# A change to a kernel

A Trainium2 kernel in raw Bass. Each change is traced through the code before it is run; then its result is given, and at the end why.

## The inputs

From the reference program:

~~~python
kernel_name = 'mk_adj_resnorm_d1_adj_r2_91486c'
_drawn_inputs = setup_inputs
def setup_inputs(seed: int=0):
    np.random.seed(seed)
    _w = jnp.asarray
    def _rec_inputs():
        import jax
        import jax.numpy as jnp
        _gk = jax.random.key(seed)
        x = -0.0005207 + 1.001 * jax.random.normal(jax.random.fold_in(_gk, 1), (4096, 128), jnp.float32)
        _w = (1.0 + jnp.arange(4096, dtype=jnp.float32)) ** (-0.5)
        _w = _w / _w.mean()
        _pij = jnp.clip(0.000976562 * _w[:, None] * _w[None, :], 0.0, 1.0)
        _a = jax.random.uniform(jax.random.fold_in(_gk, 2), (4096, 4096)) < _pij
        _a = jnp.logical_or(_a, jnp.eye(4096, dtype=bool))
        _af = _a.astype(jnp.float32)
        _af = _af * jax.random.uniform(jax.random.fold_in(_gk, 3), (4096, 4096), jnp.float32, 0.05, 1)
        adj = _af
        return (x, adj)
    x, adj = _rec_inputs()
    def _L0_gnn_setup():
        import jax, jax.numpy as jnp
        import numpy as np
        N = 4096
        D = 128
        L = 3
        def _cxin_conv(x, a, eps, W, b):
            ax = a @ x
            h = ax + (1.0 + eps[0]) * ax
            for i in range(L):
                h = jax.nn.relu(h @ W[i].T + b[i])
            return h
        key = jax.random.key(seed)
        ks = jax.random.split(key, 8)
        s = 1.0 / np.sqrt(D)
        return {'x1': jax.random.normal(ks[0], (N, D), jnp.float32), 'x2': jax.random.normal(ks[1], (N, D), jnp.float32), 'G1': jax.random.uniform(ks[2], (N, N), jnp.float32), 'G2': jax.random.uniform(ks[3], (N, N), jnp.float32), 'eps1': jnp.zeros((1,), jnp.float32), 'eps2': jnp.zeros((1,), jnp.float32), 'W1': jax.random.normal(ks[4], (L, D, D), jnp.float32) * s, 'b1': jnp.zeros((L, D), jnp.float32), 'W2': jax.random.normal(ks[5], (L, D, D), jnp.float32) * s, 'b2': jnp.zeros((L, D), jnp.float32), 'Wm': jax.random.normal(ks[6], (D, 2 * D), jnp.float32) * (1.0 / np.sqrt(2 * D)), 'bm': jnp.zeros((D,), jnp.float32)}
    _L0_gnn_all = _L0_gnn_setup()
    _L0_gnn_in = {k: v for k, v in _L0_gnn_all.items() if k in ('x2', 'eps1', 'eps2', 'W1', 'b1', 'W2', 'b2', 'Wm', 'bm')}
    del _L0_gnn_all
    return {'x': x, 'adj': adj, 'L0_gnn_x2': _L0_gnn_in['x2'], 'L0_gnn_eps1': _L0_gnn_in['eps1'], 'L0_gnn_eps2': _L0_gnn_in['eps2'], 'L0_gnn_W1': _L0_gnn_in['W1'], 'L0_gnn_b1': _L0_gnn_in['b1'], 'L0_gnn_W2': _L0_gnn_in['W2'], 'L0_gnn_b2': _L0_gnn_in['b2'], 'L0_gnn_Wm': _L0_gnn_in['Wm'], 'L0_gnn_bm': _L0_gnn_in['bm']}
def setup_inputs(seed=0):
    import zlib
    import numpy as np
    out = dict(_drawn_inputs(seed))
    spreads = {'L0_gnn_b1': (0.0, 0.1), 'L0_gnn_b2': (0.0, 0.1), 'L0_gnn_bm': (0.0, 0.1)}
    factors = {}
    for name, (base, spread) in spreads.items():
        noise = np.random.default_rng([zlib.crc32(name.encode()), seed]).standard_normal(out[name].shape)
        drawn = base * np.exp(spread * noise) if base else spread * noise
        out[name] = jnp.asarray(drawn.astype(out[name].dtype))
    for name, factor in factors.items():
        out[name] = (out[name] * factor).astype(out[name].dtype)
    return out
~~~

## The kernel

This version passes the check below. Lines that stand in the diff are not repeated here, as marked.

~~~python
from contextlib import ExitStack
import concourse.bass as bass
from concourse import mybir
ALU = mybir.AluOpType
ACT = mybir.ActivationFunctionType
F32 = mybir.dt.float32
F32R = mybir.dt.float32r
P = 128
BRANCHES = 2
LN_EPS = 1e-5
def gnn_resnorm_kernel(nc: bass.Bass, adj_tiles, x1, x2, eps, w_in_out, bias_cols, bm, out):
    CHUNKS, UNITS, _, KU, C = adj_tiles.shape
    N, D = x1.shape
    LAYERS = bias_cols.shape[2]
# ... lines 15 to 47 stand in the diff
        ln_eps = sb("ln_eps", [P, 1])
        bm_rows = sb("bm_rows", [P, Q, D])
# ... lines 50 to 70 stand in the diff
        w_hi_ready = sem("w_hi_ready")
        w_lo_ready = sem("w_lo_ready")
        small_loaded = sem("small_loaded")
        scale_ready = sem("scale_ready")
# ... lines 75 to 87 stand in the diff
        std_ready = sem("std_ready")
# ... lines 89 to 332 stand in the diff
    import concourse.bacc as bacc
    from concourse.bass_utils import run_bass_kernel_spmd
    N, D = x.shape
    C, KU = 512, 2
    chunks, q, units = N // C, C // P, N // (P * KU)
    adj_tiles = np.asarray(adj).reshape(chunks, P, q, P, units, KU).transpose(0, 4, 3, 5, 2, 1)
    adj_tiles = adj_tiles.reshape(chunks, units, P, KU, C)
    w_layers = np.concatenate([np.asarray(L0_gnn_W1), np.asarray(L0_gnn_W2)]).transpose(2, 0, 1)
    w_merge = np.asarray(L0_gnn_Wm).reshape(D, 2, D).transpose(2, 1, 0)
    arrays = {
        "adj_tiles": adj_tiles,
        "x1": np.asarray(x),
        "x2": np.asarray(L0_gnn_x2),
        "eps": np.concatenate([np.asarray(L0_gnn_eps1), np.asarray(L0_gnn_eps2)]),
        "w_in_out": np.concatenate([w_layers, w_merge], axis=1),
        "bias_cols": np.stack([np.asarray(L0_gnn_b1), np.asarray(L0_gnn_b2)]).transpose(2, 0, 1),
        "bm": np.asarray(L0_gnn_bm),
    }
    arrays = {name: np.ascontiguousarray(a) for name, a in arrays.items()}
    nc = bacc.Bacc("TRN2", target_bir_lowering=False, num_devices=1)
    args = [nc.dram_tensor(name, a.shape, mybir.dt.from_np(a.dtype), kind="ExternalInput").ap()
            for name, a in arrays.items()]
    args.append(nc.dram_tensor("out", (N, D), F32, kind="ExternalOutput").ap())
    gnn_resnorm_kernel(nc, *args)
    return run_bass_kernel_spmd(nc, [arrays], core_ids=[0]).results[0]["out"]
~~~

## The check

Each version is built for the chip and then run in the instruction-level simulator with its race detector on. The run must end, and the outputs must be finite and agree with the reference within bounds. A version can fail by a data race, a semaphore race, a deadlock, NaN or inf, wrong values, a read of memory that it has not written, or a refusal by the build. The simulator fills memory that was never written with NaN and refuses most reads of bytes that still belong to an earlier tile.

## Change 1, to the kernel above

~~~diff
--- before.py
+++ after.py
@@ -15,33 +15,39 @@
     KT = N // P
     GU = 2
     GROUPS = UNITS // GU
-    GK = GU * KU
     RING = 8
     AHEAD = RING // GU
     Q = C // P
     NW = BRANCHES * LAYERS + BRANCHES
-    XRING = 2
+    XRING = 4
+    SPLITS = LAYERS + 1
+    LAST = CHUNKS - 1
     assert D == P and UNITS % RING == 0 and C * 4 == 2048
-    x_pieces = [x.rearrange("(p k) d -> p k d", p=P) for x in (x1, x2)]
-    rows = "(c m q) d -> c m (q d)"
+    WHOLE = slice(0, C)
+    LEFT, RIGHT = slice(0, C // 2), slice(C // 2, C)
+    BR0, BR1, BR1_RIGHT = range(3)
+    branch = [0, 1, 1]
+    x_units = [x.rearrange("(p k) d -> p k d", p=P) for x in (x1, x2)]
+    rows = "(c m q) d -> c m q d"
     x_rows = x1.rearrange(rows, c=CHUNKS, q=Q)
     out_rows = out.rearrange(rows, c=CHUNKS, q=Q)
     with ExitStack() as ctx:
         def sb(name, shape, dt=F32):
             return ctx.enter_context(nc.sbuf_tensor(name, shape, dt))
-        def psum(name):
-            return ctx.enter_context(nc.psum_tensor(name, [P, C], F32))
+        def psum(name, shape):
+            return ctx.enter_context(nc.psum_tensor(name, shape, F32))
         def sem(name):
             return ctx.enter_context(nc.semaphore(name))
+        def sems(name, n):
+            return [sem(f"{name}{i}") for i in range(n)]
         adj_raw = sb("adj_raw", [P, RING, KU * C])
         adj_hi = sb("adj_hi", [P, RING, KU * C], F32R)
         adj_lo = sb("adj_lo", [P, RING, KU * C], F32R)
-        x_raw = sb("x_raw", [P, XRING, BRANCHES, GK, D])
+        x_raw = sb("x_raw", [P, XRING, BRANCHES, KU, D])
         x_hi = sb("x_hi", [P, BRANCHES, KT, D], F32R)
         x_lo = sb("x_lo", [P, BRANCHES, KT, D], F32R)
         w_raw = sb("w_raw", [P, NW, D])
-        w_hi = sb("w_hi", [P, NW, D], F32R)
-        w_lo = sb("w_lo", [P, NW, D], F32R)
+        w_split = sb("w_split", [P, NW, 2, D], F32R)
         bias = sb("bias", [P, BRANCHES, LAYERS])
         eps_raw = sb("eps_raw", [P, BRANCHES])
         scale = sb("scale", [P, BRANCHES])
@@ -50,21 +56,21 @@
         h = sb("h", [P, BRANCHES, C])
         h_hi = sb("h_hi", [P, BRANCHES, C], F32R)
         h_lo = sb("h_lo", [P, BRANCHES, C], F32R)
-        resid = sb("resid", [P, C])
-        y = sb("y", [P, C])
-        normed = sb("normed", [P, C])
+        resid = sb("resid", [P, Q, D])
+        y = sb("y", [P, Q, D])
+        normed = sb("normed", [P, Q, D])
         stats = sb("stats", [P, Q, 6])
         mean_var = sb("mean_var", [P, Q, 2])
         std = sb("std", [P, Q])
         rstd = sb("rstd", [P, Q])
-        agg = [psum(f"agg{b}") for b in range(BRANCHES)]
-        layer = [psum(f"layer{b}") for b in range(BRANCHES)]
-        merged = psum("merged")
-        adj_loaded = [sem(f"adj_loaded{s}") for s in range(RING)]
+        agg = [psum(f"agg{s}", [P, C]) for s in range(3)]
+        layer = [psum(f"layer{s}", [P, C]) for s in range(3)]
+        merged = psum("merged", [P, Q, 2, D])
+        adj_loaded = sems("adj_loaded", RING)
         adj_hi_ready = sem("adj_hi_ready")
         adj_lo_ready = sem("adj_lo_ready")
         group_done = sem("group_done")
-        x_loaded = [sem(f"x_loaded{s}") for s in range(XRING)]
+        x_loaded = sems("x_loaded", XRING)
         x_hi_ready = sem("x_hi_ready")
         x_lo_ready = sem("x_lo_ready")
         w_loaded = sem("w_loaded")
@@ -75,13 +81,15 @@
         ln_eps_ready = sem("ln_eps_ready")
         bm_loaded = sem("bm_loaded")
         agg0_done = sem("agg0_done")
-        layer_done = [sem(f"layer_done{b}") for b in range(BRANCHES)]
-        h_ready = [sem(f"h_ready{b}") for b in range(BRANCHES)]
-        h_hi_ready = [sem(f"h_hi_ready{b}") for b in range(BRANCHES)]
-        h_lo_ready = [sem(f"h_lo_ready{b}") for b in range(BRANCHES)]
+        agg1_last_done = sems("agg1_last_done", 2)
+        layer_done = sems("layer_done", 3)
+        h_ready = sems("h_ready", 3)
+        h_hi_ready = sems("h_hi_ready", 3)
+        h_lo_ready = sems("h_lo_ready", 3)
         merge_done = sem("merge_done")
         resid_loaded = sem("resid_loaded")
         resid_ready = sem("resid_ready")
+        y_part_ready = sem("y_part_ready")
         y_ready = sem("y_ready")
         stats_ready = sem("stats_ready")
         mean_var_ready = sem("mean_var_ready")
@@ -89,244 +97,361 @@
         rstd_ready = sem("rstd_ready")
         normed_ready = sem("normed_ready")
         stored = sem("stored")
-        SPLITS = LAYERS + 1
+        stored_last = sems("stored_last", 2)
+        def first(c):
+            return isinstance(c, int) and c == 0
+        def count(s, c, per_chunk, k):
+            return k if s == BR1_RIGHT else c * per_chunk + k
+        def halves(c):
+            if isinstance(c, int) and c == LAST:
+                return [(BR0, WHOLE), (BR1, LEFT), (BR1_RIGHT, RIGHT)]
+            return [(BR0, WHOLE), (BR1, WHOLE)]
         block = ctx.enter_context(nc.Block())
         @block.sync
         def _(sp):
             def load_unit(c, u):
-                if not (isinstance(c, int) and c == 0 and u < RING):
+                if not (first(c) and u < RING):
                     sp.wait_ge(adj_lo_ready, c * UNITS + (u - RING + 1))
                 sp.dma_start(adj_raw[:, u % RING, :],
                              adj_tiles[bass.ds(c, 1), u].rearrange("a p k i -> p (a k i)")
                              ).then_inc(adj_loaded[u % RING], 16)
-            def load_x(g):
-                if g >= XRING:
-                    sp.wait_ge(x_lo_ready, g - XRING + 1)
+            def load_x(u):
+                if u >= XRING:
+                    sp.wait_ge(x_lo_ready, u - XRING + 1)
                 for b in range(BRANCHES):
-                    sp.dma_start(x_raw[:, g % XRING, b], x_pieces[b][:, g * GK:(g + 1) * GK, :]
-                                 ).then_inc(x_loaded[g % XRING], 16)
-            for g in range(GROUPS):
-                load_x(g)
-                for u in range(g * GU, (g + 1) * GU):
-                    load_unit(0, u)
+                    sp.dma_start(x_raw[:, u % XRING, b], x_units[b][:, u * KU:(u + 1) * KU, :]
+                                 ).then_inc(x_loaded[u % XRING], 16)
+            for u in range(UNITS):
+                load_x(u)
+                load_unit(0, u)
+                if u == AHEAD:
+                    sp.dma_start(w_raw[:, :, :], w_in_out).then_inc(w_loaded, 16)
+                    sp.dma_start(bias[:, :, :], bias_cols).then_inc(small_loaded, 16)
+                    sp.dma_start(eps_raw[:, :], eps.rearrange("(a b) -> a b", a=1).to_broadcast([P, BRANCHES])
+                                 ).then_inc(small_loaded, 16)
+                    sp.dma_start(bm_rows[:, :, :],
+                                 bm.rearrange("(a q d) -> a q d", a=1, q=1).to_broadcast([P, Q, D])
+                                 ).then_inc(bm_loaded, 16)
             with sp.Fori(1, CHUNKS) as c:
                 for u in range(UNITS):
                     load_unit(c, u)
+            for half in range(2):
+                at = slice(half * Q // 2, (half + 1) * Q // 2)
+                sp.wait_ge(normed_ready, LAST * Q + at.stop)
+                sp.dma_start(out_rows[LAST][:, at, :], normed[:, at, :]).then_inc(stored_last[half], 16)
+            for half in range(2):
+                sp.wait_ge(stored_last[half], 16)
         @block.gpsimd
         def _(pool):
-            pool.dma_start(bm_rows[:, :, :], bm.rearrange("(a q d) -> a q d", a=1, q=1).to_broadcast([P, Q, D])
-                           ).then_inc(bm_loaded, 16)
-            pool.wait_ge(bm_loaded, 16)
             def residual(c):
-                pool.dma_start(resid[:, :], x_rows[bass.ds(c, 1)].rearrange("a m n -> (a m) n")
+                pool.dma_start(resid[:, :, :], x_rows[bass.ds(c, 1)].rearrange("a m q d -> (a m) q d")
                                ).then_inc(resid_loaded, 16)
                 pool.wait_ge(resid_loaded, c * 16 + 16)
-                nc.gpsimd.tensor_tensor(resid[:, :], resid[:, :], bm_rows[:, :, :].rearrange("p q d -> p (q d)"),
+                nc.gpsimd.tensor_tensor(resid[:, :, :], resid[:, :, :], bm_rows[:, :, :],
                                         ALU.add).then_inc(resid_ready, 1)
             def store(c):
                 pool.wait_ge(normed_ready, (c + 1) * Q)
-                pool.dma_start(out_rows[bass.ds(c, 1)].rearrange("a m n -> (a m) n"), normed[:, :]
+                pool.dma_start(out_rows[bass.ds(c, 1)].rearrange("a m q d -> (a m) q d"), normed[:, :, :]
                                ).then_inc(stored, 16)
+            pool.wait_ge(bm_loaded, 16)
             residual(0)
             with pool.Fori(1, CHUNKS) as c:
+                pool.wait_ge(y_part_ready, c)
+                residual(c)
                 store(c - 1)
-                pool.wait_ge(y_ready, c)
-                residual(c)
-            store(CHUNKS - 1)
-            pool.wait_ge(stored, 16 * CHUNKS)
+            pool.wait_ge(stored, 16 * LAST)
         @block.scalar
         def _(act):
-            def split_x(g):
-                act.wait_ge(x_loaded[g % XRING], 16 * BRANCHES * (g // XRING + 1))
-                nc.scalar.activation(x_hi[:, :, g * GK:(g + 1) * GK, :], x_raw[:, g % XRING], ACT.Copy
+            def split_x(u):
+                act.wait_ge(x_loaded[u % XRING], 16 * BRANCHES * (u // XRING + 1))
+                nc.scalar.activation(x_hi[:, :, u * KU:(u + 1) * KU, :], x_raw[:, u % XRING], ACT.Copy
                                      ).then_inc(x_hi_ready, 1)
+            def split_unit(c, u):
+                act.wait_ge(adj_loaded[u % RING], c * (16 * UNITS // RING) + 16 * (u // RING + 1))
+                nc.scalar.activation(adj_hi[:, u % RING, :], adj_raw[:, u % RING, :], ACT.Copy
+                                     ).then_inc(adj_hi_ready, 1)
             def split_group(c, g):
-                if not (isinstance(c, int) and c == 0 and g < AHEAD):
+                if not (first(c) and g < AHEAD):
                     act.wait_ge(group_done, c * GROUPS + (g - AHEAD + 1))
                 for u in range(g * GU, (g + 1) * GU):
-                    act.wait_ge(adj_loaded[u % RING], c * (16 * UNITS // RING) + 16 * (u // RING + 1))
-                    nc.scalar.activation(adj_hi[:, u % RING, :], adj_raw[:, u % RING, :], ACT.Copy
-                                         ).then_inc(adj_hi_ready, 1)
-            def split_agg(c):
-                for b in range(BRANCHES):
-                    if b == 0:
-                        act.wait_ge(agg0_done, c + 1)
-                    else:
-                        act.wait_ge(group_done, (c + 1) * GROUPS)
-                    if not (isinstance(c, int) and c == 0):
-                        act.wait_ge(merge_done, c)
-                    nc.scalar.activation(h_hi[:, b, :], agg[b][:, :], ACT.Copy, scale=scale[:, b:b + 1]
-                                         ).then_inc(h_hi_ready[b], 1)
-            def relu_layer(c, l):
-                for b in range(BRANCHES):
-                    act.wait_ge(layer_done[b], c * LAYERS + (l + 1))
-                    nc.scalar.activation(h[:, b, :], layer[b][:, :], ACT.Relu, bias=bias[:, b, l:l + 1]
-                                         ).then_inc(h_ready[b], 1)
-                    act.wait_ge(h_ready[b], c * LAYERS + (l + 1))
-                    nc.scalar.activation(h_hi[:, b, :], h[:, b, :], ACT.Copy).then_inc(h_hi_ready[b], 1)
-            def deviation(c):
-                act.wait_ge(mean_var_ready, (c + 1) * Q)
-                nc.scalar.activation(std[:, :], mean_var[:, :, 1], ACT.Sqrt, bias=ln_eps[:, :]
+                    if first(c):
+                        split_x(u)
+                    split_unit(c, u)
+            def split_agg(c, s, at):
+                if s == BR0:
+                    act.wait_ge(agg0_done, c + 1)
+                elif isinstance(c, int) and c == LAST:
+                    act.wait_ge(agg1_last_done[s - BR1], 1)
+                else:
+                    act.wait_ge(group_done, (c + 1) * GROUPS)
+                if not first(c):
+                    act.wait_ge(merge_done, c)
+                b = branch[s]
+                nc.scalar.activation(h_hi[:, b, at], agg[s][:, at], ACT.Copy, scale=scale[:, b:b + 1]
+                                     ).then_inc(h_hi_ready[s], 1)
+            def relu(c, s, at, l):
+                b = branch[s]
+                act.wait_ge(layer_done[s], count(s, c, LAYERS, l + 1))
+                nc.scalar.activation(h_hi[:, b, at], layer[s][:, at], ACT.Relu, bias=bias[:, b, l:l + 1]
+                                     ).then_inc(h_hi_ready[s], 1)
+                nc.scalar.activation(h[:, b, at], layer[s][:, at], ACT.Relu, bias=bias[:, b, l:l + 1]
+                                     ).then_inc(h_ready[s], 1)
+            def deviation(tiles, stats_count):
+                act.wait_ge(mean_var_ready, stats_count)
+                nc.scalar.activation(std[:, tiles], mean_var[:, tiles, 1], ACT.Sqrt, bias=ln_eps[:, :]
                                      ).then_inc(std_ready, 1)
-            act.dma_start(w_raw[:, :, :], w_in_out).then_inc(w_loaded, 16)
-            act.dma_start(bias[:, :, :], bias_cols).then_inc(small_loaded, 16)
-            act.dma_start(eps_raw[:, :], eps.rearrange("(a b) -> a b", a=1).to_broadcast([P, BRANCHES])
-                          ).then_inc(small_loaded, 16)
-            for g in range(GROUPS):
-                split_x(g)
-                split_group(0, g)
-                if g == 1:
-                    act.wait_ge(w_loaded, 16)
-                    nc.scalar.activation(w_hi[:, :, :], w_raw[:, :, :], ACT.Copy).then_inc(w_hi_ready, 1)
-            act.wait_ge(small_loaded, 32)
-            act.wait_ge(scale_ready, 1)
-            act.wait_ge(ln_eps_ready, 1)
-            with act.Fori(1, CHUNKS) as c:
+            def chunk(c):
                 for g in range(GROUPS):
                     split_group(c, g)
                     if g == AHEAD - 2:
-                        split_agg(c - 1)
+                        for s, at in halves(None):
+                            split_agg(c - 1, s, at)
                     if AHEAD - 1 <= g < AHEAD - 1 + LAYERS:
-                        relu_layer(c - 1, g - (AHEAD - 1))
-                deviation(c - 1)
-            split_agg(CHUNKS - 1)
-            for l in range(LAYERS):
-                relu_layer(CHUNKS - 1, l)
-            deviation(CHUNKS - 1)
+                        for s, at in halves(None):
+                            relu(c - 1, s, at, g - (AHEAD - 1))
+                deviation(slice(0, Q), c * Q)
+            act.wait_ge(ln_eps_ready, 1)
+            nc.scalar.activation(std[:, 0:1], ln_eps[:, :], ACT.Sqrt)
+            for g in range(GROUPS):
+                split_group(0, g)
+                if g == AHEAD - 1:
+                    act.wait_ge(w_loaded, 16)
+                    nc.scalar.activation(w_split[:, :, 0, :], w_raw[:, :, :], ACT.Copy).then_inc(w_hi_ready, 1)
+            act.wait_ge(small_loaded, 32)
+            act.wait_ge(scale_ready, 1)
+            with act.Fori(1, LAST) as c:
+                chunk(c)
+            chunk(LAST)
+            br0, left, right = halves(LAST)
+            split_agg(LAST, *br0)
+            relu(LAST, *br0, 0)
+            split_agg(LAST, *left)
+            relu(LAST, *br0, 1)
+            relu(LAST, *left, 0)
+            relu(LAST, *br0, 2)
+            relu(LAST, *left, 1)
+            split_agg(LAST, *right)
+            relu(LAST, *left, 2)
+            relu(LAST, *right, 0)
+            relu(LAST, *right, 1)
+            deviation(slice(0, Q // 2), LAST * Q + Q // 2)
+            relu(LAST, *right, 2)
+            deviation(slice(Q // 2, Q), CHUNKS * Q)
         @block.vector
         def _(dve):
-            def split_x(g):
-                dve.wait_ge(x_hi_ready, g + 1)
-                at = x_hi[:, :, g * GK:(g + 1) * GK, :]
-                nc.vector.tensor_tensor(x_lo[:, :, g * GK:(g + 1) * GK, :], x_raw[:, g % XRING], at.bitcast(F32),
+            def split_x(u):
+                dve.wait_ge(x_hi_ready, u + 1)
+                at = slice(u * KU, (u + 1) * KU)
+                nc.vector.tensor_tensor(x_lo[:, :, at, :], x_raw[:, u % XRING], x_hi[:, :, at, :].bitcast(F32),
                                         ALU.subtract).then_inc(x_lo_ready, 1)
             def split_group(c, g):
                 for u in range(g * GU, (g + 1) * GU):
+                    if first(c):
+                        split_x(u)
                     dve.wait_ge(adj_hi_ready, c * UNITS + (u + 1))
                     nc.vector.tensor_tensor(adj_lo[:, u % RING, :], adj_raw[:, u % RING, :],
                                             adj_hi[:, u % RING, :].bitcast(F32), ALU.subtract
                                             ).then_inc(adj_lo_ready, 1)
-            def split_agg(c):
-                for b in range(BRANCHES):
-                    dve.wait_ge(h_hi_ready[b], c * SPLITS + 1)
-                    nc.vector.scalar_tensor_tensor(h_lo[:, b, :], agg[b][:, :], scale[:, b:b + 1],
-                                                   h_hi[:, b, :].bitcast(F32), ALU.mult, ALU.subtract
-                                                   ).then_inc(h_lo_ready[b], 1)
-            def split_layer(c, l):
-                for b in range(BRANCHES):
-                    dve.wait_ge(h_hi_ready[b], c * SPLITS + (l + 2))
-                    nc.vector.tensor_tensor(h_lo[:, b, :], h[:, b, :], h_hi[:, b, :].bitcast(F32), ALU.subtract
-                                            ).then_inc(h_lo_ready[b], 1)
-            def add_residual(c):
-                dve.wait_ge(merge_done, c + 1)
+            def split_agg(c, s, at):
+                b = branch[s]
+                dve.wait_ge(h_hi_ready[s], count(s, c, SPLITS, 1))
+                nc.vector.scalar_tensor_tensor(h_lo[:, b, at], agg[s][:, at], scale[:, b:b + 1],
+                                               h_hi[:, b, at].bitcast(F32), ALU.mult, ALU.subtract
+                                               ).then_inc(h_lo_ready[s], 1)
+            def split_layer(c, s, at, l):
+                b = branch[s]
+                dve.wait_ge(h_ready[s], count(s, c, LAYERS, l + 1))
+                nc.vector.tensor_tensor(h_lo[:, b, at], h[:, b, at], h_hi[:, b, at].bitcast(F32), ALU.subtract
+                                        ).then_inc(h_lo_ready[s], 1)
+            def add_residual(c, tiles, n):
+                dve.wait_ge(merge_done, n + 1)
                 dve.wait_ge(resid_ready, c + 1)
-                nc.vector.tensor_tensor(y[:, :], merged[:, :], resid[:, :], ALU.add).then_inc(y_ready, 1)
-                dve.wait_ge(y_ready, c + 1)
-                for q in range(Q):
-                    nc.vector.bn_stats(stats[:, q, :], y[:, q * D:(q + 1) * D]).then_inc(stats_ready, 1)
-            def aggregate_stats():
-                for q in range(Q):
+                nc.vector.tensor_tensor(y[:, tiles, :], merged[:, tiles, 0, :], resid[:, tiles, :], ALU.add
+                                        ).then_inc(y_part_ready, 1)
+                dve.wait_ge(y_part_ready, n + 1)
+                nc.vector.tensor_tensor(y[:, tiles, :], merged[:, tiles, 1, :], y[:, tiles, :], ALU.add
+                                        ).then_inc(y_ready, 1)
+            def row_stats(tiles, n):
+                dve.wait_ge(y_ready, n + 1)
+                for q in range(tiles.start, tiles.stop):
+                    nc.vector.bn_stats(stats[:, q, :], y[:, q, :]).then_inc(stats_ready, 1)
+            def aggregate_stats(tiles):
+                for q in range(tiles.start, tiles.stop):
                     nc.vector.bn_aggr(mean_var[:, q, :], stats[:, q, :]).then_inc(mean_var_ready, 1)
-            def normalize(c):
-                dve.wait_ge(std_ready, c + 1)
-                nc.vector.reciprocal(rstd[:, :], std[:, :]).then_inc(rstd_ready, 1)
-                dve.wait_ge(rstd_ready, c + 1)
-                if not (isinstance(c, int) and c == 0):
+            def normalize(c, tiles, n):
+                dve.wait_ge(std_ready, n + 1)
+                nc.vector.reciprocal(rstd[:, tiles], std[:, tiles]).then_inc(rstd_ready, 1)
+                dve.wait_ge(rstd_ready, n + 1)
+                if not first(c):
                     dve.wait_ge(stored, 16 * c)
-                for q in range(Q):
-                    nc.vector.tensor_scalar(normed[:, q * D:(q + 1) * D], y[:, q * D:(q + 1) * D],
-                                            mean_var[:, q, 0:1], rstd[:, q:q + 1], ALU.subtract, ALU.mult
-                                            ).then_inc(normed_ready, 1)
+                for q in range(tiles.start, tiles.stop):
+                    nc.vector.tensor_scalar(normed[:, q, :], y[:, q, :], mean_var[:, q, 0:1], rstd[:, q:q + 1],
+                                            ALU.subtract, ALU.mult).then_inc(normed_ready, 1)
+            def chunk(c):
+                tiles = slice(0, Q)
+                for g in range(GROUPS):
+                    split_group(c, g)
+                    if g == AHEAD - 2:
+                        for s, at in halves(None):
+                            split_agg(c - 1, s, at)
+                    if AHEAD - 1 <= g < AHEAD - 1 + LAYERS:
+                        for s, at in halves(None):
+                            split_layer(c - 1, s, at, g - (AHEAD - 1))
+                    if g == GROUPS - 2:
+                        add_residual(c - 1, tiles, c - 1)
+                        row_stats(tiles, c - 1)
+                        dve.wait_ge(stats_ready, c * Q)
+                aggregate_stats(tiles)
+                normalize(c - 1, tiles, c - 1)
             nc.vector.memset(ln_eps[:, :], LN_EPS).then_inc(ln_eps_ready, 1)
             for g in range(GROUPS):
-                split_x(g)
                 split_group(0, g)
-                if g == 1:
+                if g == AHEAD - 1:
                     dve.wait_ge(w_hi_ready, 1)
-                    nc.vector.tensor_tensor(w_lo[:, :, :], w_raw[:, :, :], w_hi[:, :, :].bitcast(F32),
+                    nc.vector.tensor_tensor(w_split[:, :, 1, :], w_raw[:, :, :], w_split[:, :, 0, :].bitcast(F32),
                                             ALU.subtract).then_inc(w_lo_ready, 1)
                     dve.wait_ge(small_loaded, 32)
                     nc.vector.tensor_scalar(scale[:, :], eps_raw[:, :], 1.0, 1.0, ALU.add, ALU.add
                                             ).then_inc(scale_ready, 1)
             dve.wait_ge(scale_ready, 1)
-            with dve.Fori(1, CHUNKS) as c:
-                for g in range(GROUPS):
-                    split_group(c, g)
-                    if g == AHEAD - 2:
-                        split_agg(c - 1)
-                    if AHEAD - 1 <= g < AHEAD - 1 + LAYERS:
-                        split_layer(c - 1, g - (AHEAD - 1))
-                    if g == AHEAD - 1 + LAYERS:
-                        add_residual(c - 1)
-                        dve.wait_ge(stats_ready, c * Q)
-                aggregate_stats()
-                normalize(c - 1)
-            split_agg(CHUNKS - 1)
-            for l in range(LAYERS):
-                split_layer(CHUNKS - 1, l)
-            add_residual(CHUNKS - 1)
+            with dve.Fori(1, LAST) as c:
+                chunk(c)
+            chunk(LAST)
+            br0, left, right = halves(LAST)
+            low, high = slice(0, Q // 2), slice(Q // 2, Q)
+            split_agg(LAST, *br0)
+            split_layer(LAST, *br0, 0)
+            split_agg(LAST, *left)
+            split_layer(LAST, *br0, 1)
+            split_layer(LAST, *left, 0)
+            split_layer(LAST, *br0, 2)
+            split_layer(LAST, *left, 1)
+            split_agg(LAST, *right)
+            split_layer(LAST, *left, 2)
+            split_layer(LAST, *right, 0)
+            add_residual(LAST, low, LAST)
+            split_layer(LAST, *right, 1)
+            row_stats(low, LAST)
+            dve.wait_ge(stats_ready, LAST * Q + low.stop)
+            aggregate_stats(low)
+            split_layer(LAST, *right, 2)
+            normalize(LAST, low, LAST)
+            add_residual(LAST, high, CHUNKS)
+            row_stats(high, CHUNKS)
             dve.wait_ge(stats_ready, CHUNKS * Q)
-            aggregate_stats()
-            normalize(CHUNKS - 1)
+            aggregate_stats(high)
+            normalize(LAST, high, CHUNKS)
         @block.tensor
         def _(pe):
-            def three_passes(acc, hi, lo, at_hi, at_lo, first, last):
-                nc.tensor.matmul(acc, hi, at_hi, start=first, stop=False)
-                nc.tensor.matmul(acc, hi, at_lo, start=False, stop=False)
-                return nc.tensor.matmul(acc, lo, at_hi, start=False, stop=last)
-            def multiply(b, units):
+            def operands(b, u, k, at):
+                kt = u * KU + k
+                cols = slice(k * C + at.start, k * C + at.stop)
+                return (kt, x_hi[:, b, kt, :], x_lo[:, b, kt, :],
+                        adj_hi[:, u % RING, cols], adj_lo[:, u % RING, cols])
+            def multiply(s, at, units):
                 for u in units:
                     for k in range(KU):
-                        kt = u * KU + k
-                        at = slice(k * C, (k + 1) * C)
-                        mm = three_passes(agg[b][:, :], x_hi[:, b, kt, :], x_lo[:, b, kt, :],
-                                          adj_hi[:, u % RING, at], adj_lo[:, u % RING, at],
-                                          kt == 0, kt == KT - 1)
+                        kt, xh, xl, ah, al = operands(branch[s], u, k, at)
+                        nc.tensor.matmul(agg[s][:, at], xh, ah, start=kt == 0, stop=False)
+                        nc.tensor.matmul(agg[s][:, at], xh, al, start=False, stop=False)
+                        mm = nc.tensor.matmul(agg[s][:, at], xl, ah, start=False, stop=kt == KT - 1)
                 return mm
+            def first_unit():
+                pe.wait_ge(x_hi_ready, 1)
+                pe.wait_ge(adj_hi_ready, 1)
+                for b in range(BRANCHES):
+                    for k in range(KU):
+                        kt, xh, xl, ah, al = operands(b, 0, k, WHOLE)
+                        nc.tensor.matmul(agg[b][:, :], xh, ah, start=kt == 0, stop=False)
+                pe.wait_ge(x_lo_ready, 1)
+                for b in range(BRANCHES):
+                    for k in range(KU):
+                        kt, xh, xl, ah, al = operands(b, 0, k, WHOLE)
+                        nc.tensor.matmul(agg[b][:, :], xl, ah, start=False, stop=False)
+                pe.wait_ge(adj_lo_ready, 1)
+                for b in range(BRANCHES):
+                    for k in range(KU):
+                        kt, xh, xl, ah, al = operands(b, 0, k, WHOLE)
+                        nc.tensor.matmul(agg[b][:, :], xh, al, start=False, stop=False)
             def group(c, g):
-                units = range(g * GU, (g + 1) * GU)
                 pe.wait_ge(adj_lo_ready, c * UNITS + (g + 1) * GU)
-                for b in range(BRANCHES):
-                    if g == 0 and not (isinstance(c, int) and c == 0):
-                        pe.wait_ge(h_lo_ready[b], c * SPLITS - (SPLITS - 1))
-                    mm = multiply(b, units)
-                    if g == GROUPS - 1 and b == 0:
+                for s, at in halves(c):
+                    if g == 0 and not first(c) and s != BR1_RIGHT:
+                        pe.wait_ge(h_lo_ready[s], c * SPLITS - (SPLITS - 1))
+                    mm = multiply(s, at, range(g * GU, (g + 1) * GU))
+                    if g == GROUPS - 1 and s == BR0:
                         mm.then_inc(agg0_done, 1)
                 mm.then_inc(group_done, 1)
-            def run_layer(c, l):
-                for b in range(BRANCHES):
-                    pe.wait_ge(h_lo_ready[b], c * SPLITS + (l + 1))
-                    w = b * LAYERS + l
-                    three_passes(layer[b][:, :], w_hi[:, w, :], w_lo[:, w, :], h_hi[:, b, :], h_lo[:, b, :],
-                                 True, True).then_inc(layer_done[b], 1)
-            def merge(c):
-                if not (isinstance(c, int) and c == 0):
-                    pe.wait_ge(y_ready, c)
-                for b in range(BRANCHES):
-                    pe.wait_ge(h_lo_ready[b], (c + 1) * SPLITS)
-                for q in range(Q):
-                    at = slice(q * P, (q + 1) * P)
-                    for b in range(BRANCHES):
+            def run_layer(c, s, at, l):
+                w = branch[s] * LAYERS + l
+                w_hi, w_lo = w_split[:, w, 0, :], w_split[:, w, 1, :]
+                b = branch[s]
+                pe.wait_ge(h_hi_ready[s], count(s, c, SPLITS, l + 1))
+                nc.tensor.matmul(layer[s][:, at], w_lo, h_hi[:, b, at], start=True, stop=False)
+                nc.tensor.matmul(layer[s][:, at], w_hi, h_hi[:, b, at], start=False, stop=False)
+                pe.wait_ge(h_lo_ready[s], count(s, c, SPLITS, l + 1))
+                nc.tensor.matmul(layer[s][:, at], w_hi, h_lo[:, b, at], start=False, stop=True
+                                 ).then_inc(layer_done[s], 1)
+            def merge(c, tiles, streams):
+                for q in range(tiles.start, tiles.stop):
+                    cols = slice(q * P, (q + 1) * P)
+                    for s in streams:
+                        b = branch[s]
                         w = BRANCHES * LAYERS + b
-                        hi, lo = h_hi[:, b, at], h_lo[:, b, at]
-                        nc.tensor.matmul(merged[:, at], hi, w_hi[:, w, :], start=b == 0, stop=False)
-                        nc.tensor.matmul(merged[:, at], hi, w_lo[:, w, :], start=False, stop=False)
-                        mm = nc.tensor.matmul(merged[:, at], lo, w_hi[:, w, :], start=False, stop=b == BRANCHES - 1)
+                        if q == tiles.start:
+                            pe.wait_ge(h_lo_ready[s], count(s, c, SPLITS, SPLITS))
+                        nc.tensor.matmul(merged[:, q, :, :], h_hi[:, b, cols], w_split[:, w, :, :],
+                                         start=b == 0, stop=False)
+                        mm = nc.tensor.matmul(merged[:, q, 0, :], h_lo[:, b, cols], w_split[:, w, 0, :],
+                                              start=False, stop=b == BRANCHES - 1)
                 mm.then_inc(merge_done, 1)
-            for g in range(GROUPS):
-                pe.wait_ge(x_lo_ready, g + 1)
-                group(0, g)
-            pe.wait_ge(w_lo_ready, 1)
-            with pe.Fori(1, CHUNKS) as c:
-                for g in range(GROUPS):
+            def chunk(c, groups):
+                for g in groups:
                     group(c, g)
                     if g < LAYERS:
-                        run_layer(c - 1, g)
+                        for s, at in halves(None):
+                            run_layer(c - 1, s, at, g)
                     if g == LAYERS:
-                        merge(c - 1)
-            for l in range(LAYERS):
-                run_layer(CHUNKS - 1, l)
-            merge(CHUNKS - 1)
+                        if not (isinstance(c, int) and c == 1):
+                            pe.wait_ge(y_ready, c - 1)
+                        merge(c - 1, slice(0, Q), (BR0, BR1))
+            first_unit()
+            for u in range(1, UNITS - GU):
+                pe.wait_ge(x_lo_ready, u + 1)
+                pe.wait_ge(adj_lo_ready, u + 1)
+                for s in (BR0, BR1):
+                    mm = multiply(s, WHOLE, [u])
+                if u % GU == GU - 1:
+                    mm.then_inc(group_done, 1)
+            pe.wait_ge(x_lo_ready, UNITS)
+            group(0, GROUPS - 1)
+            pe.wait_ge(w_lo_ready, 1)
+            chunk(1, range(GROUPS))
+            with pe.Fori(2, LAST) as c:
+                chunk(c, range(GROUPS))
+            chunk(LAST, range(GROUPS - AHEAD))
+            br0, left, right = halves(LAST)
+            tail = range((GROUPS - AHEAD) * GU, UNITS)
+            pe.wait_ge(adj_lo_ready, CHUNKS * UNITS)
+            multiply(*br0, tail).then_inc(agg0_done, 1)
+            multiply(*left, tail[:RING // 2])
+            run_layer(LAST, *br0, 0)
+            multiply(*left, tail[RING // 2:]).then_inc(agg1_last_done[0], 1)
+            multiply(*right, tail[:2])
+            run_layer(LAST, *br0, 1)
+            multiply(*right, tail[2:4])
+            run_layer(LAST, *left, 0)
+            multiply(*right, tail[4:6])
+            run_layer(LAST, *br0, 2)
+            run_layer(LAST, *left, 1)
+            multiply(*right, tail[6:]).then_inc(agg1_last_done[1], 1)
+            run_layer(LAST, *left, 2)
+            run_layer(LAST, *right, 0)
+            pe.wait_ge(y_ready, LAST)
+            merge(LAST, slice(0, Q // 2), (BR0, BR1))
+            run_layer(LAST, *right, 1)
+            run_layer(LAST, *right, 2)
+            merge(LAST, slice(Q // 2, Q), (BR0, BR1_RIGHT))
 def kernel(x, adj, L0_gnn_x2, L0_gnn_eps1, L0_gnn_eps2, L0_gnn_W1, L0_gnn_b1, L0_gnn_W2, L0_gnn_b2,
            L0_gnn_Wm, L0_gnn_bm):
     import numpy as np
~~~

### Trace

1. The hunks in order.
   - Constants: `XRING` 2 to 4, `SPLITS`, `LAST`, three streams `BR0, BR1, BR1_RIGHT`, half-column slices, and x loaded by unit.
   - Buffers: `x_raw` is reshaped, `w_hi`/`w_lo` become `w_split`, and `resid`, `y`, `normed` become 3-D. PSUM holds three `agg`, three `layer` and a `merged` of [P, 4, 2, 128].
   - Semaphores: per-stream triples, `agg1_last_done`, `y_part_ready`, `stored_last`.
   - SP: x by unit, weights at u == 4, and the last chunk stored in halves.
   - Pool: `residual(c)` now precedes `store(c - 1)`.
   - ACT: `relu` reads `layer` twice and drops its wait on `h_ready`; there is a dummy Sqrt and a new tail.
   - DVE: two adds form `y`, statistics by halves, new tail.
   - PE: `first_unit`, split waits in `run_layer`, wider merge matmuls, new tail.

2. Sizes: CHUNKS = 8, UNITS = 16, GROUPS = 8, AHEAD = 4, Q = 4, LAST = 7. The PSUM tensors take 3 + 3 + 2 = 8 banks, which is exactly the 8 the Trainium skill's PSUM page gives. `merged` is 1024 fp32, so q = 0, 1 share one bank and q = 2, 3 the other. `x_raw` stays 8 KiB per partition (4·2·2·128·4), and `w_split` equals the old pair. SBUF does not grow.

3. Does SP's new x ring overwrite early? Unit 4 takes slot 0 after `x_lo_ready` 1, and that DVE subtract itself followed `x_hi_ready` 1. Unit 15 waits for 12. ACT waits for 32·(u//4+1), so both DMAs of a slot are in. Each slot has its own semaphore. Closed.

4. Does the first chunk on PE count properly? `first_unit` uses unit 0 with start only at kt 0, in separate banks per branch. The loop covers u = 1..13 and increments `group_done` at 1, 3, ..., 13, seven times; `group(0, 7)` brings 8. ACT's group 4 needs 1 and group 7 needs 4. No cycle appears, and each lo operand is waited for before its matmul.

5. Do the merge matmuls clear a live group's written-bits? For q = 0, b = 0 starts 256 columns, then the lo product adds to the first 128, then b = 1 adds. Only after that does q = 1 start and clear the bank's bits; q = 0 receives nothing more. The data remain. In the tail, DVE reads the q = 0, 1 bank while PE writes the q = 2, 3 bank. That is disjoint, and the `y_ready` wait for 7 protects the earlier reads.

6. Residual and store. Pool at c = 1 waits `y_part_ready` 1, which is the add that consumed `resid`, then reloads it. At c = 7 it waits for 7. DVE's in-place second add waits n + 1. Each add takes only one PSUM input. `store(6)` needs `normed_ready` 28, and the tail's `normalize` waits `stored` 112 before overwriting. SP waits 30 and 32, matching two increments per half. The halves have separate completion semaphores.

7. Statistics counts. After seven chunks the counts are 28; low gives 30 and high 32, and both `stats_ready` waits and the deviations' `mean_var_ready` waits agree. `merge_done` reaches 7, then 8 and 9, against n + 1 = 8 and 9. Closed by arithmetic.

8. Last chunk aggregation. Groups 0..3 raise `group_done` to 60, enough for ACT's group 7, which waits 56 + 4. `agg[2]` starts at kt 0 in its own bank. Left and right have separate `agg1_last_done` semaphores, each waited for 1. The split of the right half of `h_hi` waits `merge_done` 7, so chunk 6's merge has read it.

9. Does DVE see a finished `h_hi` when it waits only `h_ready`? ACT issues the `h_hi` activation first and the `h` activation second. The Trainium skill's PSUM page calls the ScalarE queue strict FIFO. The later activation's count therefore stands behind the earlier one, and DVE needs no separate wait on it.

10. The new `relu` has two reads of one bank:
    `nc.scalar.activation(h_hi[:, b, at], layer[s][:, at], ACT.Relu, ...).then_inc(h_hi_ready[s], 1)`
    then
    `nc.scalar.activation(h[:, b, at], layer[s][:, at], ACT.Relu, ...).then_inc(h_ready[s], 1)`.
    Who holds PE off `layer[s]` until the second read ends? `run_layer` for the next layer says `pe.wait_ge(h_hi_ready[s], count(s, c, SPLITS, l + 1))` and at once `nc.tensor.matmul(layer[s][:, at], w_lo, h_hi[:, b, at], start=True, stop=False)`. The `h_lo_ready` wait, which carries `h_ready` through DVE, stands after two matmuls that already write the bank.

11. By hand for chunk 0, stream 0: the aggregate split makes `h_hi_ready[0]` 1, and layer 0 is computed. Relu 0's first activation makes it 2. Layer 1 waits for exactly 2, then overwrites `layer[0]`, while the second activation of relu 0 may only be beginning to read it. The old body waited `h_lo_ready` before its first matmul, and its relu read `layer` once.

12. Does an adjacency wait order it indirectly? Before layer 1, in chunk c, PE has waited `adj_lo_ready` c·16 + 4. ACT's relu 0 comes after its split of group 3, units 6 and 7. The awaited units precede the relu on ACT, so they prove nothing about the second read. Layer 2 is alike: 6 units awaited, relu 1 after group 4.

13. Might long aggregation hide it? In the loop, group matmuls separate the layers and may mask the timing, without ordering anything. In the tail, `run_layer(LAST, *right, 1)` is followed directly by `run_layer(LAST, *right, 2)`. PE sits waiting for `h_hi_ready[2]` = 3, the first activation of relu 1. ACT then runs the second, reading `layer[2]` columns 256..511, while PE writes the same columns. The PSUM page warns that a TensorE write beside a ScalarE read in one bank and quadrant is a collision.

14. Weighing: counts, space, bank flags and rings hold. The unguarded second read of `layer[s]` recurs for each layer above the first and has real overlap in the tail. Corrupted `h` would follow from it, but the unordered access comes first. The expectation is a data race on the layer bank between ACT and PE.

Verdict before the run: it fails with a data race (chance of passing: 5 in 100).

### Result

The version failed with a data race.

~~~text
PsumBankConflict: PSUM bank conflict (core 0): PE WRITE(layer0) and the earlier Activation READ(layer0) both use PSUM bank 3, partitions 0-31, and nothing orders them: the earlier instruction is Activation instruction #46 and engine PE is only synchronized with Activation instructions through #45.
Prior Instruction I-428 : ACT Activation out=[dt.float32@h_set:[[1024, 128], [1, 512]]] in=[dt.float32@layer0_set:[[512, 128], [1, 512]], dt.float32@bias_set:[[6, 128], [1, 1]], 1, 0] func=ActivationFunctionType.Relu  update:S[h_ready0]++1
Current Instruction I-1211 :  PE Matmult wait:S[h_hi_ready0]>=2 out=[dt.float32@layer0_set:[[512, 128], [1, 512]]] in=[dt.float32r@h_hi_set:[[1024, 128], [1, 512]], dt.float32r@w_split_set+384:[[2048, 128], [1, 128]]] start_tensor_calc=True stop_tensor_calc=False tile_size=(128, 128) tile_position=(0, 0) 
~~~

## Trying a fix

Step 10 names this fault and step 11 its counts. Activation #46 is the second `Relu` (I-428), which updates `h_ready0`. PE's I-1211 writes `layer0`, PSUM bank 3, after `S[h_hi_ready0]>=2`, which reaches only #45. PE must also await `h_ready[s]`.

~~~diff
--- before.py
+++ after.py
@@ -388,4 +388,6 @@
                 b = branch[s]
                 pe.wait_ge(h_hi_ready[s], count(s, c, SPLITS, l + 1))
+                if l > 0:
+                    pe.wait_ge(h_ready[s], count(s, c, LAYERS, l))
                 nc.tensor.matmul(layer[s][:, at], w_lo, h_hi[:, b, at], start=True, stop=False)
                 nc.tensor.matmul(layer[s][:, at], w_hi, h_hi[:, b, at], start=False, stop=False)
~~~

Layer l now waits for c·3 + l increments of `h_ready`, or l on the right stream, so both reads precede its write. Layer 0 is covered by the previous merge's `h_lo_ready` wait; the right stream's bank is fresh. No cycle arises: ACT issues the second activation without a further wait. Buffers and increments stay unchanged. The main risk is another fault in the long rewritten tail, hidden so far. Chance of passing: 88 in 100.

The patched version passed the check.

The pass confirms in the simulator that the `h_ready[s]` wait closes the fault for layers 1 and 2; the patched version was not run on a chip. It is a cure: both reads now precede the write. It gives up the overlap of the second `Relu` with the first two matmuls of those layers. The DVE subtract can still overlap them. For these layers the retained `h_hi_ready[s]` wait is redundant, since `h_ready[s]` is posted later by ACT.

## Why change 1 failed

The deciding rule, in the message and in the Trainium skill's PSUM page, is that a TensorE write and a ScalarE read must be kept apart per bank and quadrant. Before the change, one wait on `h_lo_ready` ahead of all three matmuls protected the bank, and `relu` read it once. The page says overlap raises `PSUM_COLLISION` with mostly wrong read data. A chip would be at risk too; that the tail is the likeliest place is inferred from step 13, not run.

The trace in hindsight. The forecast of a data race was right, and steps 10 and 11 decided it; both hold.

Recounted: seven `group_done` increments in the first-chunk loop plus one give 8; 56 + 4 = 60 for the last chunk's group 7; `normed_ready` 28, 30 and 32; `merge_done` 7, 8 and 9; 3 + 3 + 2 = 8 banks.

The patched version keeps the merge, statistics, store and x-ring lines, so its pass supports steps 3 to 8 in the simulator. Step 9's reliance on ScalarE order also stays in that version. Step 13's masking by aggregation was a hedge; the checker objected inside the main schedule without needing the tail.

To carry over. When a second reader of a PSUM bank is added behind the activation whose semaphore releases the next writer, check that the writer's wait before its first matmul also covers the second read. A later wait before the last matmul of the group does not protect the bank.
